# Deeper tile ring and more group-1 rows sent ahead in the expert tile pipeline of the conditional MoE kernel

A Trainium2 kernel in raw Bass, reviewed for correctness before it was run.

## The reference

~~~python
import numpy as np
import jax
import jax.numpy as jnp
def _softmax(x, axis=-1):
    return jax.nn.softmax(x, axis=axis)
def _gelu(x):
    return jax.nn.gelu(x, approximate=True)
def _silu(x):
    return jax.nn.silu(x)
def _sigmoid(x):
    return jax.nn.sigmoid(x)
def _layernorm(x, axis=-1, eps=1e-05):
    m = jnp.mean(x, axis=axis, keepdims=True)
    v = jnp.var(x, axis=axis, keepdims=True)
    return (x - m) / jnp.sqrt(v + eps)
def _scatter_add(tgt, idx, src, axis=0):
    return tgt.at[idx].add(src)
def _segment_sum(src, seg, n):
    return jax.ops.segment_sum(src, seg, n)
kernel_name = 'mk_cond_seq_d1_seqx_r8_09b598'
def setup_inputs(seed: int=0):
    np.random.seed(seed)
    _w = jnp.asarray
    def _rec_inputs():
        import jax
        import jax.numpy as jnp
        _rk = jax.random.key(seed)
        x = -0.0002928 + 1 * jax.random.normal(jax.random.fold_in(_rk, 1), (128, 32, 128), jnp.float32)
        _lenS = 32 - jax.random.randint(jax.random.fold_in(_rk, 7), (128,), 0, max(1, 32 // 4) + 1, jnp.int32)
        _lenS2 = 32 - jax.random.randint(jax.random.fold_in(_rk, 8), (128,), 0, max(1, 32 // 4) + 1, jnp.int32)
        itok_B_6_14 = jax.random.randint(jax.random.fold_in(_rk, 11), (128,), 6, 15, jnp.int32)
        return (x, itok_B_6_14)
    x, itok_B_6_14 = _rec_inputs()
    def _L0_cond_setup():
        import jax, jax.numpy as jnp
        import numpy as np
        D = 128
        E = 8
        FF = 512
        TOPK = 2
        S = 32
        SE = 64
        SH = 128
        B, T = (2, 256)
        def _forward(x, subject_ids, ln_g, ln_b, subj_emb, hyp_w1, hyp_b1, hyp_w2, hyp_b2, sty_w1, sty_b1, sty_w2, sty_b2, router_w, exp_w1, exp_b1, exp_w2, exp_b2):
            mu = x.mean(-1, keepdims=True)
            var = x.var(-1, keepdims=True)
            h = (x - mu) * jax.lax.rsqrt(var + 1e-05) * ln_g + ln_b
            m_t = h.mean(1, keepdims=True)
            v_t = h.var(1, keepdims=True)
            h_norm = (h - m_t) * jax.lax.rsqrt(v_t + 1e-08)
            se = subj_emb[subject_ids]
            hyp = jax.nn.relu(se @ hyp_w1 + hyp_b1) @ hyp_w2 + hyp_b2
            sty = jax.nn.relu(hyp @ sty_w1 + sty_b1) @ sty_w2 + sty_b2
            gamma, beta = jnp.split(sty, 2, axis=-1)
            gamma = jax.nn.softplus(gamma) + 1e-08
            h = h_norm * gamma[:, None, :] + beta[:, None, :]
            h_flat = h.reshape(-1, D)
            probs = jax.nn.softmax(h_flat @ router_w, axis=-1)
            gates, idx = jax.lax.top_k(probs, TOPK)
            gates = gates / gates.sum(-1, keepdims=True)
            N = h_flat.shape[0]
            combine = jnp.zeros((N, E), h_flat.dtype).at[jnp.arange(N)[:, None], idx].add(gates)
            hid = jax.nn.relu(jnp.einsum('nd,edf->nef', h_flat, exp_w1) + exp_b1)
            eout = jnp.einsum('nef,efd->ned', hid, exp_w2) + exp_b2
            y = jnp.einsum('ned,ne->nd', eout, combine)
            return x + y.reshape(x.shape)
        key = jax.random.key(seed)
        ks = jax.random.split(key, 16)
        n = lambda k, sh, s=0.02: jax.random.normal(k, sh, dtype=jnp.float32) * s
        return {'x': jax.random.normal(ks[0], (B, T, D), dtype=jnp.float32), 'subject_ids': jax.random.randint(ks[1], (B,), 0, S), 'ln_g': jnp.ones((D,), jnp.float32), 'ln_b': jnp.zeros((D,), jnp.float32), 'subj_emb': n(ks[2], (S, SE)), 'hyp_w1': n(ks[3], (SE, SH), 1.0 / np.sqrt(SE)), 'hyp_b1': jnp.zeros((SH,), jnp.float32), 'hyp_w2': n(ks[4], (SH, SH), 1.0 / np.sqrt(SH)), 'hyp_b2': jnp.zeros((SH,), jnp.float32), 'sty_w1': n(ks[5], (SH, SH // 2), 1.0 / np.sqrt(SH)), 'sty_b1': jnp.zeros((SH // 2,), jnp.float32), 'sty_w2': n(ks[6], (SH // 2, 2 * D), 1.0 / np.sqrt(SH // 2)), 'sty_b2': jnp.zeros((2 * D,), jnp.float32), 'router_w': n(ks[7], (D, E), 1.0 / np.sqrt(D)), 'exp_w1': n(ks[8], (E, D, FF), 1.0 / np.sqrt(D)), 'exp_b1': jnp.zeros((E, FF), jnp.float32), 'exp_w2': n(ks[9], (E, FF, D), 1.0 / np.sqrt(FF)), 'exp_b2': jnp.zeros((E, D), jnp.float32)}
    _L0_cond_all = _L0_cond_setup()
    _L0_cond_in = {k: v for k, v in _L0_cond_all.items() if k in ('ln_g', 'ln_b', 'subj_emb', 'hyp_w1', 'hyp_b1', 'hyp_w2', 'hyp_b2', 'sty_w1', 'sty_b1', 'sty_w2', 'sty_b2', 'router_w', 'exp_w1', 'exp_b1', 'exp_w2', 'exp_b2')}
    del _L0_cond_all
    return {'x': x, 'itok_B_6_14': itok_B_6_14, 'L0_cond_ln_g': _L0_cond_in['ln_g'], 'L0_cond_ln_b': _L0_cond_in['ln_b'], 'L0_cond_subj_emb': _L0_cond_in['subj_emb'], 'L0_cond_hyp_w1': _L0_cond_in['hyp_w1'], 'L0_cond_hyp_b1': _L0_cond_in['hyp_b1'], 'L0_cond_hyp_w2': _L0_cond_in['hyp_w2'], 'L0_cond_hyp_b2': _L0_cond_in['hyp_b2'], 'L0_cond_sty_w1': _L0_cond_in['sty_w1'], 'L0_cond_sty_b1': _L0_cond_in['sty_b1'], 'L0_cond_sty_w2': _L0_cond_in['sty_w2'], 'L0_cond_sty_b2': _L0_cond_in['sty_b2'], 'L0_cond_router_w': _L0_cond_in['router_w'], 'L0_cond_exp_w1': _L0_cond_in['exp_w1'], 'L0_cond_exp_b1': _L0_cond_in['exp_b1'], 'L0_cond_exp_w2': _L0_cond_in['exp_w2'], 'L0_cond_exp_b2': _L0_cond_in['exp_b2']}
def reference(x, itok_B_6_14, L0_cond_ln_g, L0_cond_ln_b, L0_cond_subj_emb, L0_cond_hyp_w1, L0_cond_hyp_b1, L0_cond_hyp_w2, L0_cond_hyp_b2, L0_cond_sty_w1, L0_cond_sty_b1, L0_cond_sty_w2, L0_cond_sty_b2, L0_cond_router_w, L0_cond_exp_w1, L0_cond_exp_b1, L0_cond_exp_w2, L0_cond_exp_b2):
    import jax
    import jax.numpy as jnp
    def _L0_cond_ref(x, subject_ids, ln_g, ln_b, subj_emb, hyp_w1, hyp_b1, hyp_w2, hyp_b2, sty_w1, sty_b1, sty_w2, sty_b2, router_w, exp_w1, exp_b1, exp_w2, exp_b2):
        import jax, jax.numpy as jnp
        import numpy as np
        D = 128
        E = 8
        FF = 512
        TOPK = 2
        S = 32
        SE = 64
        SH = 128
        B, T = (2, 256)
        def _forward(x, subject_ids, ln_g, ln_b, subj_emb, hyp_w1, hyp_b1, hyp_w2, hyp_b2, sty_w1, sty_b1, sty_w2, sty_b2, router_w, exp_w1, exp_b1, exp_w2, exp_b2):
            mu = x.mean(-1, keepdims=True)
            var = x.var(-1, keepdims=True)
            h = (x - mu) * jax.lax.rsqrt(var + 1e-05) * ln_g + ln_b
            m_t = h.mean(1, keepdims=True)
            v_t = h.var(1, keepdims=True)
            h_norm = (h - m_t) * jax.lax.rsqrt(v_t + 1e-08)
            se = subj_emb[subject_ids]
            hyp = jax.nn.relu(se @ hyp_w1 + hyp_b1) @ hyp_w2 + hyp_b2
            sty = jax.nn.relu(hyp @ sty_w1 + sty_b1) @ sty_w2 + sty_b2
            gamma, beta = jnp.split(sty, 2, axis=-1)
            gamma = jax.nn.softplus(gamma) + 1e-08
            h = h_norm * gamma[:, None, :] + beta[:, None, :]
            h_flat = h.reshape(-1, D)
            probs = jax.nn.softmax(h_flat @ router_w, axis=-1)
            gates, idx = jax.lax.top_k(probs, TOPK)
            gates = gates / gates.sum(-1, keepdims=True)
            N = h_flat.shape[0]
            combine = jnp.zeros((N, E), h_flat.dtype).at[jnp.arange(N)[:, None], idx].add(gates)
            hid = jax.nn.relu(jnp.einsum('nd,edf->nef', h_flat, exp_w1) + exp_b1)
            eout = jnp.einsum('nef,efd->ned', hid, exp_w2) + exp_b2
            y = jnp.einsum('ned,ne->nd', eout, combine)
            return x + y.reshape(x.shape)
        return _forward(x, subject_ids, ln_g, ln_b, subj_emb, hyp_w1, hyp_b1, hyp_w2, hyp_b2, sty_w1, sty_b1, sty_w2, sty_b2, router_w, exp_w1, exp_b1, exp_w2, exp_b2)
    x = _L0_cond_ref(x, itok_B_6_14, L0_cond_ln_g, L0_cond_ln_b, L0_cond_subj_emb, L0_cond_hyp_w1, L0_cond_hyp_b1, L0_cond_hyp_w2, L0_cond_hyp_b2, L0_cond_sty_w1, L0_cond_sty_b1, L0_cond_sty_w2, L0_cond_sty_b2, L0_cond_router_w, L0_cond_exp_w1, L0_cond_exp_b1, L0_cond_exp_w2, L0_cond_exp_b2)
    return x
_drawn_inputs = setup_inputs
def setup_inputs(seed=0):
    import zlib
    import numpy as np
    out = dict(_drawn_inputs(seed))
    spreads = {'L0_cond_ln_g': (1.0, 0.2),
     'L0_cond_ln_b': (0.0, 0.1),
     'L0_cond_hyp_b1': (0.0, 0.1),
     'L0_cond_hyp_b2': (0.0, 0.1),
     'L0_cond_sty_b1': (0.0, 0.1),
     'L0_cond_sty_b2': (0.0, 0.1),
     'L0_cond_exp_b1': (0.0, 0.1),
     'L0_cond_exp_b2': (0.0, 0.1)}
    factors = {}
    for name, (base, spread) in spreads.items():
        noise = np.random.default_rng([zlib.crc32(name.encode()), seed]).standard_normal(out[name].shape)
        drawn = base * np.exp(spread * noise) if base else spread * noise
        out[name] = jnp.asarray(drawn.astype(out[name].dtype))
    for name, factor in factors.items():
        out[name] = (out[name] * factor).astype(out[name].dtype)
    return out
~~~

## The kernel before

This version passed the check below.

~~~python
import concourse.bass as bass
from concourse import mybir
from contextlib import ExitStack
B, T, D = 128, 32, 128
E, FF = 8, 512
SE, SH, S2 = 64, 128, 64
P = 128
FC = FF // P
TOPK = 2
GROUP_T = (12, 20)
GROUPS = len(GROUP_T)
T0 = (0, 12, 32)
LOAD_T = 8
CHUNK = 4
NCH = T // CHUNK
ROW = D + 2
MIN_TILES = [TOPK * n * B // P for n in GROUP_T]
TILES = [m + E - 1 for m in MIN_TILES]
NT = sum(TILES)
REGION = [n * B + P for n in GROUP_T]
GROUP_ROWS = [E * r + (E - 1) * P for r in REGION]
GROUP_AT = [0, GROUP_ROWS[0]]
TABLE_ROWS = sum(GROUP_ROWS)
AHEAD = 10
SPREAD = TILES[0] - 6
MEAN_PE, VAR_PE = 5, 5
NOWHERE = 1 << 20
RING = 8
EPS_LN, EPS_IN, EPS_SP = 1e-5, 1e-8, 1e-8
BIG = 1e30
def later(i, n):
    return i >= n if isinstance(i, int) else True
def is_tile(i):
    return 0 <= i < NT if isinstance(i, int) else True
def each_tile(eng, n_tiles, step):
    for k in range(RING):
        step(0, k)
    with eng.Fori(1, NT // RING, 1) as turn:
        for k in range(RING):
            step(turn, k)
    for i in range(NT // RING * RING, n_tiles):
        step(i // RING, i % RING)
def conditional_moe_kernel(nc, x, ids, ln_g, ln_b, subj_emb, hyp_w1, hyp_b1, hyp_w2, hyp_b2,
                           sty_w1, sty_b1, sty_w2, sty_b2, router_w, exp_w1, exp_b1, exp_w2, exp_b2, out):
    fp32, i32 = mybir.dt.float32, mybir.dt.int32
    ALU, ACT, AX = mybir.AluOpType, mybir.ActivationFunctionType, mybir.AxisListType
    ctx = ExitStack()
    with ctx:
        def sb(name, shape, dt=fp32):
            return ctx.enter_context(nc.sbuf_tensor(name, shape, dt))
        def sem(name):
            return ctx.enter_context(nc.semaphore(name))
        rows = nc.dram_tensor("rows", [TABLE_ROWS, ROW], fp32, kind="Internal").ap()
        results = nc.dram_tensor("results", [TOPK * B * T, D], fp32, kind="Internal").ap()
        X = sb("X", [P, T, D])
        Z = sb("Z", [P, T, D])
        Q = sb("Q", [P, T, D])
        H = sb("H", [P, T, ROW])
        W1 = sb("W1", [P, E * FF])
        W2 = sb("W2", [P, E * FC * D])
        b1raw = sb("b1raw", [E * FC, P])
        B1 = sb("B1", [P, E * FC])
        B2 = sb("B2", [P, E * D])
        ident = sb("ident", [P, P])
        lower = sb("lower", [P, P])
        ones = sb("ones", [P, max(GROUP_T) * E])
        filling = sb("filling", [P, ROW])
        idx = sb("idx", [P, 1], i32)
        se = sb("se", [P, SE])
        seT = sb("seT", [SE, P])
        hyp1T = sb("hyp1T", [SH, P])
        hyp2T = sb("hyp2T", [SH, P])
        sty1T = sb("sty1T", [S2, P])
        w_hyp1 = sb("w_hyp1", [SE, SH])
        w_hyp2 = sb("w_hyp2", [SH, SH])
        w_sty1 = sb("w_sty1", [SH, S2])
        w_sty2 = sb("w_sty2", [S2, 2 * D])
        b_hyp1 = sb("b_hyp1", [SH, 1])
        b_hyp2 = sb("b_hyp2", [SH, 1])
        b_sty1 = sb("b_sty1", [S2, 1])
        b_sty2 = sb("b_sty2", [1, 2 * D])
        w_router = sb("w_router", [D, E])
        gB = sb("gB", [P, D])
        bB = sb("bB", [P, D])
        stats = sb("stats", [P, T, 6])
        st = sb("st", [P, 6, T])
        gam = sb("gam", [P, 4, D])
        co = sb("co", [P, 10, D])
        mk = sb("mk", [P, TOPK, T * E])
        rt = sb("rt", [P, 6, T * E])
        rs = sb("rs", [P, 12, T])
        gate = sb("gate", [P, TOPK, T])
        tie = sb("tie", [P, E])
        tie_i = sb("tie_i", [P, E], i32)
        both = sb("both", [P, E * T])
        scan = sb("scan", [P, GROUPS + E * T])
        cnt = sb("cnt", [P, 4, GROUPS * E])
        first = sb("first", [P, GROUPS * E])
        first_i = sb("first_i", [P, GROUPS * E], i32)
        place = sb("place", [P, TOPK, T], i32)
        tt = sb("tt", [1, 6, GROUPS * E])
        tt_i = sb("tt_i", [1, 2, GROUPS * E], i32)
        tw = sb("tw", [1, 2, max(TILES) * E])
        at = sb("at", [1, max(TILES)])
        at_i = sb("at_i", [1, max(TILES)], i32)
        tn = sb("tn", [1, 4, max(TILES)])
        row_of = sb("row_of", [1, NT], i32)
        bias_of = sb("bias_of", [1, NT], i32)
        expert_of = sb("expert_of", [1, NT], i32)
        fill_at = sb("fill_at", [1, GROUPS * E], i32)
        tile_in = sb("tile_in", [P, RING, ROW])
        hT = sb("hT", [P, 2, P])
        w1_tile = sb("w1_tile", [P, 2, FF])
        hid = sb("hid", [P, 2, FC, P])
        y = sb("y", [P, RING, D])
        ps = ctx.enter_context(nc.psum_tensor("ps", [P, 8, 512], fp32))
        pSeT, pHyp1, pHyp2, pSty1 = ps[0:SE, 0, 0:P], ps[0:SH, 0, P:2 * P], ps[0:SH, 0, 2 * P:3 * P], ps[0:S2, 0, 3 * P:4 * P]
        pSty = ps[:, 1, 0:2 * D]
        pMean, pVar = ps[:, 2, :], ps[:, 3, :]
        pLogit = ps[:, 1, 2 * D:2 * D + T * E]
        pCount = ps[:, 0, 0:2 * GROUPS * E]
        pHT = [ps[:, 4 + n, :] for n in range(4)]
        pHid = [ps[:, 2 * n:2 * n + 2, 0:2 * P].rearrange("p b (c r) -> p b c r", r=P) for n in range(2)]
        pB1 = ps[:, 0, P:P + E * FC]
        pTile, pY = [ps[:, 4 + n, 0:P] for n in range(2)], [ps[:, 6 + n, 0:D] for n in range(2)]
        x_in = [sem(f"x_in{c}") for c in range(T // LOAD_T)]
        ids_in, se_in, style_in, norm_in = sem("ids_in"), sem("se_in"), sem("style_in"), sem("norm_in")
        w1_in, w2_in, b1_in, b2_in = sem("w1_in"), sem("w2_in"), sem("b1_in"), sem("b2_in")
        ident_ready, consts = sem("ident_ready"), sem("consts")
        pool_step, dve_step, act_step = sem("pool_step"), sem("dve_step"), sem("act_step")
        seT_ps, seT_sb, hyp1_ps, hyp1_sb, hyp2_ps, hyp2_sb, sty1_ps, sty1_sb, sty_ps = (
            sem(n) for n in ("seT_ps", "seT_sb", "hyp1_ps", "hyp1_sb", "hyp2_ps", "hyp2_sb", "sty1_ps", "sty1_sb", "sty_ps"))
        gamma_ln = sem("gamma_ln")
        var_ready, sd_ready, rsd_ready, z_ready, z_act, mean_ps = (
            sem(n) for n in ("var_ready", "sd_ready", "rsd_ready", "z_ready", "z_act", "mean_ps"))
        zc_ready, sq_ready, var_ps, vt_ready, sdt_ready = (
            sem(n) for n in ("zc_ready", "sq_ready", "var_ps", "vt_ready", "sdt_ready"))
        h_ready, hT_ps, hT_sb, logit_ps = sem("h_ready"), sem("hT_ps"), sem("hT_sb"), sem("logit_ps")
        d_ready, exp_ready, runs_ready, count_ps = sem("d_ready"), sem("exp_ready"), sem("runs_ready"), sem("count_ps")
        second_ready = sem("second_ready")
        place_ready, gate_ready, fill_ready, tiles_ready = (
            sem(n) for n in ("place_ready", "gate_ready", "fill_ready", "tiles_ready"))
        b1_ps, b1_sb = sem("b1_ps"), sem("b1_sb")
        sent = [[sem(f"sent{c}_{k}") for k in range(TOPK)] for c in range(NCH)]
        filled = [sem(f"filled{g}") for g in range(GROUPS)]
        loaded = [sem(f"loaded{n}") for n in range(RING)]
        returned = [sem(f"returned{n}") for n in range(RING)]
        to_return = sem("to_return")
        tile_ps, tile_sb, hid_ps, hid_sb, y_ps, y_sum, y_sb = (
            sem(n) for n in ("tile_ps", "tile_sb", "hid_ps", "hid_sb", "y_ps", "y_sum", "y_sb"))
        to_bias = sem("to_bias")
        back_in = [[sem(f"back{c}_{k}") for k in range(TOPK)] for c in range(NCH)]
        sum_ready, out_early, out_ready, out_done = (
            sem(n) for n in ("sum_ready", "out_early", "out_ready", "out_done"))
        block = ctx.enter_context(nc.Block())
        def tiles_left(n):
            return 16 * n
        chunks_of = [range(T0[g] // CHUNK, T0[g + 1] // CHUNK) for g in range(GROUPS)]
        res = results.rearrange("(k b t) d -> k b t d", k=TOPK, b=B)
        @block.sync
        def _(sp):
            for c in range(T // LOAD_T):
                t = slice(c * LOAD_T, (c + 1) * LOAD_T)
                sp.dma_start(X[:, t, :], x[:, t, :]).then_inc(x_in[c], 16)
            sp.wait_ge(style_in, 16 * 8)
            sp.wait_ge(se_in, 16)
            sp.dma_start(W1[:, :].rearrange("d (e f) -> d e f", e=E), exp_w1.rearrange("e d f -> d e f")).then_inc(w1_in, 16)
            sp.dma_start(b1raw[:, :], exp_b1.rearrange("e (c p) -> (e c) p", p=P)).then_inc(b1_in, 16)
            sp.dma_start(B2[:, :], exp_b2.rearrange("(a e) d -> a (e d)", a=1).to_broadcast([P, E * D])).then_inc(b2_in, 16)
            sp.dma_start(W2[:, :].rearrange("p (n d) -> p n d", d=D), exp_w2.rearrange("e (c p) d -> p (e c) d", p=P)).then_inc(w2_in, 16)
            sp.wait_ge(consts, 1)
            for g in range(GROUPS):
                r = GROUP_AT[g] + E * REGION[g]
                sp.dma_start(rows[r:r + (E - 1) * P, :].rearrange("(n p) w -> p n w", p=P),
                             filling[:, :].rearrange("p (a w) -> p a w", a=1).to_broadcast([P, E - 1, ROW])).then_inc(filled[g], 16)
            def fill(g):
                sp.wait_ge(fill_ready, g + 1)
                for e in range(E):
                    j = g * E + e
                    r = sp.value_load(fill_at[0:1, j:j + 1], min_val=0, max_val=TABLE_ROWS - P)
                    sp.dma_start(rows[bass.ds(r, P), :], filling[:, :]).then_inc(filled[g], 16)
            fill(0)
            fill(1)
            def load(turn, k):
                i = turn * RING + k
                r = sp.value_load(row_of[0:1, bass.ds(i, 1)], min_val=0, max_val=TABLE_ROWS - P)
                if later(turn, 1):
                    sp.wait_ge(returned[k], tiles_left(turn))
                sp.dma_start(tile_in[:, k, :], rows[bass.ds(r, P), :]).then_inc(loaded[k], 16)
            def loads(first, last):
                lo, hi = max(-(-first // RING), 1), last // RING
                for i in range(first, min(lo * RING, last)):
                    load(i // RING, i % RING)
                if hi > lo:
                    with sp.Fori(lo, hi, 1) as turn:
                        for k in range(RING):
                            load(turn, k)
                for i in range(max(hi, lo) * RING, last):
                    load(i // RING, i % RING)
            def group_written(g):
                for c in chunks_of[g]:
                    for k in range(TOPK):
                        sp.wait_ge(sent[c][k], 16 * CHUNK)
                sp.wait_ge(filled[g], 16 * (E + 1))
            def results_back(g):
                for c in chunks_of[g]:
                    t = slice(c * CHUNK, (c + 1) * CHUNK)
                    sp.dma_start(Z[:, t, :], res[0][:, t, :]).then_inc(back_in[c][0], 16)
                    sp.dma_start(Q[:, t, :], res[1][:, t, :]).then_inc(back_in[c][1], 16)
            def put_out(c):
                t = slice(c * CHUNK, (c + 1) * CHUNK)
                sp.dma_start(out[:, t, :], X[:, t, :]).then_inc(out_done, 16)
            sp.wait_ge(tiles_ready, 1)
            group_written(0)
            loads(0, TILES[0])
            sp.wait_ge(tiles_ready, 2)
            group_written(1)
            early = NT // RING * RING - 2 * RING
            loads(TILES[0], early)
            for n in range(RING):
                sp.wait_ge(returned[n], tiles_left(len(range(n, TILES[0], RING))))
            results_back(0)
            loads(early, NT)
            for n, c in enumerate(chunks_of[0]):
                sp.wait_ge(out_early, n + 1)
                put_out(c)
            for n in range(RING):
                sp.wait_ge(returned[n], tiles_left(len(range(n, NT, RING))))
            results_back(1)
            for n, c in enumerate(chunks_of[1]):
                sp.wait_ge(out_ready, n + 1)
                put_out(c)
            sp.wait_ge(out_done, 16 * NCH)
        @block.gpsimd
        def _(pool):
            steps = [0]
            def settle(ins):
                steps[0] += 1
                ins.then_inc(pool_step, 1)
                pool.wait_ge(pool_step, steps[0])
            settle(pool.memset(ident[:, :], 0.0))
            pool.affine_select(out=ident[:, :], in_=ident[:, :], compare_op=ALU.not_equal, fill=1.0,
                               base=0, pattern=[[-1, P]], channel_multiplier=1).then_inc(ident_ready, 1)
            pool.memset(ones[:, :], 1.0).then_inc(ident_ready, 1)
            pool.wait_ge(ids_in, 16)
            pool.indirect_dma_start(out=se[:, :], out_offset=None, in_=subj_emb[:, :],
                                    in_offset=bass.IndirectOffsetOnAxis(ap=idx[:, 0:1], axis=0)).then_inc(se_in, 16)
            pool.memset(lower[:, :], 1.0)
            pool.memset(scan[:, :], 0.0)
            settle(pool.memset(filling[:, :], 0.0))
            pool.iota(filling[:, D + 1:D + 2].bitcast(i32), [[0, 1]], base=NOWHERE, channel_multiplier=0)
            pool.affine_select(out=lower[:, :], in_=lower[:, :], compare_op=ALU.is_gt, fill=0.0,
                               base=0, pattern=[[1, P]], channel_multiplier=-1)
            pool.iota(at_i[:, :], [[P, max(TILES)]], base=0, channel_multiplier=0)
            for g in range(GROUPS):
                pool.iota(first_i[:, g * E:(g + 1) * E], [[REGION[g], E]], base=GROUP_AT[g] - 1, channel_multiplier=0)
            settle(pool.iota(tie_i[:, :], [[-1, E]], base=E, channel_multiplier=0))
            pool.tensor_copy(at[:, :], at_i[:, :])
            pool.tensor_copy(first[:, :], first_i[:, :])
            pool.tensor_copy(tie[:, :], tie_i[:, :]).then_inc(consts, 1)
            settle(pool.iota(H[:, :, D + 1:D + 2].bitcast(i32), [[1, T], [0, 1]], base=0, channel_multiplier=T))
            def send(t, k):
                pool.indirect_dma_start(out=rows[:, :], out_offset=bass.IndirectOffsetOnAxis(ap=place[:, k, t:t + 1], axis=0),
                                        in_=H[:, t, :], in_offset=None).then_inc(sent[t // CHUNK][k], 16)
            def turn_over(c):
                pool.wait_ge(sent[c][0], 16 * CHUNK)
                t = slice(c * CHUNK, (c + 1) * CHUNK)
                pool.iota(H[:, t, D + 1:D + 2].bitcast(i32), [[1, CHUNK], [0, 1]], base=B * T + c * CHUNK, channel_multiplier=T)
                settle(pool.tensor_copy(H[:, t, D:D + 1], gate[:, 1, t].rearrange("p (t a) -> p t a", a=1)))
            def sends(g, which):
                n = GROUP_T[g]
                for s in which:
                    k, t = s // n, T0[g] + s % n
                    if s == 0:
                        pool.wait_ge(h_ready, T0[g + 1] // CHUNK)
                        pool.wait_ge(place_ready, 2 * g + 2)
                        pool.wait_ge(gate_ready, g + 1)
                    if k == 1 and t % CHUNK == 0:
                        turn_over(t // CHUNK)
                    send(t, k)
            limit = pool.to_reg(TOPK * B * T - 1)
            def give_back(turn, k):
                i = turn * RING + k
                pool.wait_ge(y_sb, i + 1)
                if not isinstance(i, int):
                    pool.sem_inc(to_return, 1)
                pool.indirect_dma_start(out=results[:, :],
                                        out_offset=bass.IndirectOffsetOnAxis(ap=tile_in[:, k, D + 1:D + 2].bitcast(i32), axis=0),
                                        in_=y[:, k, :], in_offset=None,
                                        bounds_check=limit, oob_is_err=False).then_inc(returned[k], 16)
            sends(0, range(TOPK * GROUP_T[0]))
            sends(1, range(AHEAD))
            left = TOPK * GROUP_T[1] - AHEAD
            for i in range(TILES[0]):
                give_back(i // RING, i % RING)
                done, now = (left * min(a, SPREAD) // SPREAD for a in (i, i + 1))
                sends(1, range(AHEAD + done, AHEAD + now))
            for i in range(TILES[0], -(-TILES[0] // RING) * RING):
                give_back(i // RING, i % RING)
            last_turns = (NT // RING - 1) * RING
            with pool.Fori(-(-TILES[0] // RING), NT // RING - 1, 1) as turn:
                for k in range(RING):
                    give_back(turn, k)
            for i in range(last_turns, NT):
                give_back(i // RING, i % RING)
                n, which = divmod(i - last_turns - 4, 2)
                if 0 <= n < len(chunks_of[0]):
                    c = chunks_of[0][n]
                    t = slice(c * CHUNK, (c + 1) * CHUNK)
                    if which == 0:
                        pool.wait_ge(back_in[c][0], 16)
                        pool.wait_ge(back_in[c][1], 16)
                        settle(pool.tensor_tensor(Z[:, t, :], Z[:, t, :], Q[:, t, :], ALU.add))
                    else:
                        pool.tensor_tensor(X[:, t, :], X[:, t, :], Z[:, t, :], ALU.add).then_inc(out_early, 1)
        @block.scalar
        def _(act):
            act.dma_start(idx[:, :], ids.rearrange("(b a) -> b a", a=1)).then_inc(ids_in, 16)
            act.dma_start(w_hyp1[:, :], hyp_w1).then_inc(style_in, 16)
            act.dma_start(w_hyp2[:, :], hyp_w2).then_inc(style_in, 16)
            act.dma_start(w_sty1[:, :], sty_w1).then_inc(style_in, 16)
            act.dma_start(w_sty2[:, :], sty_w2).then_inc(style_in, 16)
            act.dma_start(b_hyp1[:, :], hyp_b1.rearrange("(b a) -> b a", a=1)).then_inc(style_in, 16)
            act.dma_start(b_hyp2[:, :], hyp_b2.rearrange("(b a) -> b a", a=1)).then_inc(style_in, 16)
            act.dma_start(b_sty1[:, :], sty_b1.rearrange("(b a) -> b a", a=1)).then_inc(style_in, 16)
            act.dma_start(b_sty2[:, :], sty_b2.rearrange("(a b) -> a b", a=1)).then_inc(style_in, 16)
            act.dma_start(w_router[:, :], router_w).then_inc(norm_in, 16)
            act.dma_start(gB[:, :], ln_g.rearrange("(a b) -> a b", a=1).to_broadcast([P, D])).then_inc(norm_in, 16)
            act.dma_start(bB[:, :], ln_b.rearrange("(a b) -> a b", a=1).to_broadcast([P, D])).then_inc(norm_in, 16)
            def layer_sd(c):
                t = slice(c * LOAD_T, (c + 1) * LOAD_T)
                act.wait_ge(var_ready, c + 1)
                act.activation(st[:, 2, t], st[:, 1, t], ACT.Sqrt).then_inc(sd_ready, 1)
            def layer_norm(c):
                act.wait_ge(rsd_ready, c + 1)
                for t in range(c * LOAD_T + LOAD_T // 2, (c + 1) * LOAD_T):
                    last = act.activation(Z[:, t, :], X[:, t, :], ACT.Identity, scale=st[:, 3, t:t + 1], bias=st[:, 5, t:t + 1])
                last.then_inc(z_act, 1)
            layer_sd(0)
            act.wait_ge(style_in, 16 * 8)
            act.wait_ge(hyp1_ps, 1)
            act.activation(hyp1T[:, :], pHyp1, ACT.Relu, bias=b_hyp1[:, :]).then_inc(hyp1_sb, 1)
            layer_sd(1)
            layer_norm(0)
            act.wait_ge(hyp2_ps, 1)
            act.activation(hyp2T[:, :], pHyp2, ACT.Identity, bias=b_hyp2[:, :]).then_inc(hyp2_sb, 1)
            layer_sd(2)
            layer_norm(1)
            act.wait_ge(sty1_ps, 1)
            act.activation(sty1T[:, :], pSty1, ACT.Relu, bias=b_sty1[:, :]).then_inc(sty1_sb, 1)
            layer_sd(3)
            layer_norm(2)
            layer_norm(3)
            act.wait_ge(sty_ps, 1)
            act.activation(gam[:, 0, :], pSty[:, 0:D], ACT.Abs).then_inc(act_step, 1)
            act.wait_ge(act_step, 1)
            act.activation(gam[:, 1, :], gam[:, 0, :], ACT.Exp, scale=-1.0).then_inc(act_step, 1)
            act.wait_ge(act_step, 2)
            act.activation(gam[:, 2, :], gam[:, 1, :], ACT.Ln, bias=1.0).then_inc(gamma_ln, 1)
            for n in range(NCH):
                act.wait_ge(zc_ready, n + 1)
                act.activation(Q[:, 4 * n:4 * n + 4, :], Q[:, 4 * n:4 * n + 4, :], ACT.Square).then_inc(sq_ready, 1)
            act.wait_ge(vt_ready, 1)
            act.activation(co[:, 3, :], co[:, 2, :], ACT.Sqrt).then_inc(sdt_ready, 1)
            def turned_out(g):
                for n in chunks_of[g]:
                    act.wait_ge(hT_ps, n + 1)
                    act.activation(Q[:, 4 * n:4 * n + 4, :], pHT[n % 4].rearrange("p (t d) -> p t d", d=P), ACT.Copy).then_inc(hT_sb, 1)
            def exponentials(g):
                te = slice(T0[g] * E, T0[g + 1] * E)
                t = slice(T0[g], T0[g + 1])
                act.wait_ge(d_ready, g + 1)
                act.activation(rt[:, 1, te], rt[:, 0, te], ACT.Exp)
                act.wait_ge(second_ready, g + 1)
                act.activation(rs[:, 8, t], rs[:, 2, t], ACT.Exp).then_inc(exp_ready, 1)
            act.wait_ge(var_ps, 1)
            act.wait_ge(vt_ready, 1)
            act.wait_ge(b1_ps, 1)
            act.activation(B1[:, :], pB1, ACT.Copy).then_inc(b1_sb, 1)
            turned_out(0)
            exponentials(0)
            turned_out(1)
            exponentials(1)
            act.wait_ge(tiles_ready, GROUPS)
            act.wait_ge(b1_sb, 1)
            def step(turn, k):
                i = turn * RING + k
                if is_tile(i - 1):
                    b = act.value_load(bias_of[0:1, bass.ds(i - 1, 1)], min_val=0, max_val=(E - 1) * FC)
                    if later(i, 3):
                        act.wait_ge(y_ps, i - 2)
                    for c in range(FC):
                        if c % 2 == 0:
                            act.wait_ge(hid_ps, 2 * i - 1 + c // 2)
                            act.sem_inc(to_bias, 1)
                        last = act.activation(hid[:, (k - 1) % 2, c, :], pHid[(k - 1) % 2][:, c // 2, c % 2, :], ACT.Relu, bias=B1[:, bass.ds(b + c, 1)])
                    last.then_inc(hid_sb, 1)
                if is_tile(i - 3):
                    m = (k - 3) % RING
                    act.wait_ge(y_sum, i - 2)
                    act.activation(y[:, m, :], y[:, m, :], ACT.Copy, scale=tile_in[:, m, D:D + 1]).then_inc(y_sb, 1)
            each_tile(act, NT + 3, step)
        @block.vector
        def _(dve):
            steps = [0]
            def settle(ins):
                steps[0] += 1
                ins.then_inc(dve_step, 1)
                dve.wait_ge(dve_step, steps[0])
            def over_t(ap, n):
                return ap.rearrange("p (a d) -> p a d", a=1).to_broadcast([P, n, D])
            def over_e(ap, n):
                return ap.rearrange("p (t a) -> p t a", a=1).to_broadcast([P, n, E])
            V = nc.vector
            MEAN, VAR, SD, RSD, TMP, MRSD = range(6)
            def layer_stats(c):
                dve.wait_ge(x_in[c], 16)
                for t in range(c * LOAD_T, (c + 1) * LOAD_T):
                    last = V.bn_stats(stats[:, t, :], X[:, t, :])
                settle(last)
                t = slice(c * LOAD_T, (c + 1) * LOAD_T)
                me, mo, ve, vo = (stats[:, t, n] for n in (1, 4, 2, 5))
                V.tensor_tensor(st[:, MEAN, t], me, mo, ALU.add)
                V.tensor_tensor(st[:, VAR, t], ve, vo, ALU.add)
                settle(V.tensor_tensor(st[:, TMP, t], me, mo, ALU.subtract))
                V.tensor_scalar(st[:, MEAN, t], st[:, MEAN, t], 0.5, None, ALU.mult)
                V.tensor_scalar(st[:, VAR, t], st[:, VAR, t], 1.0 / D, EPS_LN, ALU.mult, ALU.add)
                settle(V.scalar_tensor_tensor(st[:, TMP, t], st[:, TMP, t], 0.25, st[:, TMP, t], ALU.mult, ALU.mult))
                V.tensor_tensor(st[:, VAR, t], st[:, VAR, t], st[:, TMP, t], ALU.add).then_inc(var_ready, 1)
            def layer_norm(c):
                t = slice(c * LOAD_T, (c + 1) * LOAD_T)
                dve.wait_ge(sd_ready, c + 1)
                settle(V.reciprocal(st[:, RSD, t], st[:, SD, t]))
                V.scalar_tensor_tensor(st[:, MRSD, t], st[:, MEAN, t], -1.0, st[:, RSD, t], ALU.mult, ALU.mult).then_inc(rsd_ready, 1)
                for t in range(c * LOAD_T, c * LOAD_T + LOAD_T // 2):
                    last = V.tensor_scalar(Z[:, t, :], X[:, t, :], st[:, MEAN, t:t + 1], st[:, RSD, t:t + 1], ALU.subtract, ALU.mult)
                last.then_inc(z_ready, 1)
            for c in range(T // LOAD_T + 1):
                if c < T // LOAD_T:
                    layer_stats(c)
                if c == 0:
                    dve.wait_ge(seT_ps, 1)
                    V.tensor_copy(seT[:, :], pSeT).then_inc(seT_sb, 1)
                if c >= 1:
                    layer_norm(c - 1)
            MZ, VZ, VT, SDT, RT, GG, MT, G2, A, C = range(10)
            dve.wait_ge(norm_in, 16 * 3)
            V.tensor_tensor(co[:, G2, :], gB[:, :], gB[:, :], ALU.mult)
            dve.wait_ge(z_act, T // LOAD_T)
            dve.wait_ge(z_ready, T // LOAD_T)
            V.tensor_reduce(co[:, RT, :], Z[:, 4 * MEAN_PE:, :].rearrange("p t d -> p d t"), AX.X, ALU.add)
            dve.wait_ge(mean_ps, 1)
            settle(V.tensor_reduce(co[:, MZ, :], pMean.rearrange("p (t d) -> p d t", d=D), AX.X, ALU.add))
            settle(V.tensor_tensor(co[:, MZ, :], co[:, MZ, :], co[:, RT, :], ALU.add))
            settle(V.tensor_scalar(co[:, MZ, :], co[:, MZ, :], 1.0 / T, None, ALU.mult))
            for n in range(NCH):
                V.tensor_tensor(Q[:, 4 * n:4 * n + 4, :], Z[:, 4 * n:4 * n + 4, :], over_t(co[:, MZ, :], 4), ALU.subtract).then_inc(zc_ready, 1)
            dve.wait_ge(gamma_ln, 1)
            settle(V.scalar_tensor_tensor(gam[:, 3, :], pSty[:, 0:D], 0.0, gam[:, 2, :], ALU.max, ALU.add))
            settle(V.tensor_scalar(gam[:, 3, :], gam[:, 3, :], EPS_SP, None, ALU.add))
            V.tensor_tensor(co[:, GG, :], gB[:, :], gam[:, 3, :], ALU.mult)
            settle(V.tensor_tensor(co[:, MT, :], co[:, MZ, :], gB[:, :], ALU.mult))
            settle(V.tensor_tensor(co[:, MT, :], co[:, MT, :], bB[:, :], ALU.add))
            settle(V.tensor_tensor(co[:, MT, :], bB[:, :], co[:, MT, :], ALU.subtract))
            V.tensor_tensor(co[:, MT, :], co[:, MT, :], gam[:, 3, :], ALU.mult)
            dve.wait_ge(sq_ready, NCH)
            V.tensor_reduce(co[:, RT, :], Q[:, 4 * VAR_PE:, :].rearrange("p t d -> p d t"), AX.X, ALU.add)
            dve.wait_ge(var_ps, 1)
            settle(V.tensor_reduce(co[:, VZ, :], pVar.rearrange("p (t d) -> p d t", d=D), AX.X, ALU.add))
            settle(V.tensor_tensor(co[:, VZ, :], co[:, VZ, :], co[:, RT, :], ALU.add))
            settle(V.scalar_tensor_tensor(co[:, VT, :], co[:, VZ, :], 1.0 / T, co[:, G2, :], ALU.mult, ALU.mult))
            V.tensor_scalar(co[:, VT, :], co[:, VT, :], EPS_IN, None, ALU.add).then_inc(vt_ready, 1)
            dve.wait_ge(sdt_ready, 1)
            settle(V.reciprocal(co[:, RT, :], co[:, SDT, :]))
            V.tensor_tensor(co[:, A, :], co[:, GG, :], co[:, RT, :], ALU.mult)
            settle(V.tensor_tensor(co[:, C, :], co[:, MT, :], co[:, RT, :], ALU.mult))
            settle(V.tensor_tensor(co[:, C, :], co[:, C, :], pSty[:, D:2 * D], ALU.add))
            def make_h(n):
                t = slice(4 * n, 4 * n + 4)
                settle(V.tensor_tensor(H[:, t, 0:D], Z[:, t, :], over_t(co[:, A, :], 4), ALU.mult))
                V.tensor_tensor(H[:, t, 0:D], H[:, t, 0:D], over_t(co[:, C, :], 4), ALU.add).then_inc(h_ready, 1)
            D0, EX, S0, D1, GE, S1 = range(6)
            def route(g):
                n, ts = GROUP_T[g], slice(T0[g], T0[g + 1])
                cols = slice(T0[g] * E, T0[g + 1] * E)
                te = lambda ap: ap[:, cols].rearrange("p (t e) -> p t e", e=E)
                e_t = lambda ap: ap.rearrange("p (e t) -> p t e", e=E)
                tie_bc = tie[:, :].rearrange("p (a e) -> p a e", a=1).to_broadcast([P, n, E])
                J = slice(g * E, (g + 1) * E)
                dve.wait_ge(logit_ps, g + 1)
                settle(V.tensor_reduce(rs[:, 0, ts], te(pLogit), AX.X, ALU.max))
                V.tensor_tensor(te(rt[:, D0, :]), te(pLogit), over_e(rs[:, 0, ts], n), ALU.subtract).then_inc(d_ready, 1)
                dve.wait_ge(d_ready, g + 1)
                settle(V.scalar_tensor_tensor(te(rt[:, S0, :]), te(rt[:, D0, :]), 0.0, tie_bc, ALU.is_ge, ALU.mult))
                settle(V.tensor_reduce(rs[:, 1, ts], te(rt[:, S0, :]), AX.X, ALU.max))
                settle(V.tensor_tensor(te(mk[:, 0, :]), te(rt[:, S0, :]), over_e(rs[:, 1, ts], n), ALU.is_equal))
                settle(V.scalar_tensor_tensor(rt[:, D1, cols], mk[:, 0, cols], -BIG, rt[:, D0, cols], ALU.mult, ALU.add))
                V.tensor_reduce(rs[:, 2, ts], te(rt[:, D1, :]), AX.X, ALU.max).then_inc(second_ready, 1)
                dve.wait_ge(second_ready, g + 1)
                settle(V.tensor_tensor(te(rt[:, GE, :]), te(rt[:, D1, :]), over_e(rs[:, 2, ts], n), ALU.is_ge))
                settle(V.tensor_tensor(te(rt[:, GE, :]), te(rt[:, GE, :]), tie_bc, ALU.mult))
                settle(V.tensor_reduce(rs[:, 3, ts], te(rt[:, GE, :]), AX.X, ALU.max))
                settle(V.tensor_tensor(te(mk[:, 1, :]), te(rt[:, GE, :]), over_e(rs[:, 3, ts], n), ALU.is_equal))
                both_g = both[:, cols]
                s0 = g + T0[g] * E
                scan_g = scan[:, s0 + 1:s0 + 1 + n * E]
                settle(V.tensor_tensor(e_t(both_g), te(mk[:, 0, :]), te(mk[:, 1, :]), ALU.add))
                settle(V.tensor_tensor_scan(scan_g, ones[:, 0:n * E], both_g, 0.0, ALU.mult, ALU.add))
                ends, starts = scan[:, s0 + n:s0 + n * E + 1:n], scan[:, s0:s0 + n * (E - 1) + 1:n]
                V.tensor_tensor(cnt[:, 0, J], ends, starts, ALU.subtract).then_inc(runs_ready, 1)
                V.tensor_tensor(cnt[:, 1, J], first[:, J], starts, ALU.subtract)
                dve.wait_ge(exp_ready, g + 1)
                settle(V.tensor_reduce(rs[:, 4, ts], te(rt[:, EX, :]), AX.X, ALU.add))
                settle(V.reciprocal(rs[:, 5, ts], rs[:, 4, ts]))
                settle(V.tensor_tensor(rs[:, 6, ts], rs[:, 8, ts], rs[:, 5, ts], ALU.mult))
                settle(V.tensor_tensor(rs[:, 7, ts], rs[:, 5, ts], rs[:, 6, ts], ALU.add))
                dve.wait_ge(count_ps, g + 1)
                V.tensor_tensor(cnt[:, 2, J], cnt[:, 1, J], pCount[:, J], ALU.add)
                settle(V.reciprocal(rs[:, 9, ts], rs[:, 7, ts]))
                V.tensor_tensor(gate[:, 1, ts], rs[:, 6, ts], rs[:, 9, ts], ALU.mult)
                V.tensor_tensor(H[:, ts, D], rs[:, 5, ts], rs[:, 9, ts], ALU.mult).then_inc(gate_ready, 1)
                settle(V.tensor_tensor(both_g.rearrange("p (j t) -> p j t", t=n), scan_g.rearrange("p (j t) -> p j t", t=n),
                                       cnt[:, 2, J].rearrange("p (j a) -> p j a", a=1).to_broadcast([P, E, n]), ALU.add))
                V.tensor_tensor(te(rt[:, S0, :]), e_t(both_g), te(mk[:, 0, :]), ALU.mult)
                settle(V.tensor_tensor(te(rt[:, S1, :]), e_t(both_g), te(mk[:, 1, :]), ALU.mult))
                V.tensor_reduce(rs[:, 10, ts], te(rt[:, S0, :]), AX.X, ALU.add)
                settle(V.tensor_reduce(rs[:, 11, ts], te(rt[:, S1, :]), AX.X, ALU.add))
                V.tensor_copy(place[:, 0, ts], rs[:, 10, ts]).then_inc(place_ready, 1)
                V.tensor_copy(place[:, 1, ts], rs[:, 11, ts]).then_inc(place_ready, 1)
            def list_tiles(g):
                J = slice(g * E, (g + 1) * E)
                total = pCount[0:1, GROUPS * E + g * E:GROUPS * E + (g + 1) * E]
                settle(V.scalar_tensor_tensor(tt[:, 5, J], first[0:1, J], 1.0, total, ALU.add, ALU.add))
                V.tensor_copy(fill_at[:, J], tt[:, 5, J]).then_inc(fill_ready, 1)
                settle(V.tensor_scalar(tt[:, 0, J], total, float(P - 1), None, ALU.add))
                settle(V.tensor_copy(tt_i[:, 0, J], tt[:, 0, J]))
                settle(V.tensor_scalar(tt_i[:, 1, J], tt_i[:, 0, J], P.bit_length() - 1, P.bit_length() - 1,
                                       ALU.logical_shift_right, ALU.logical_shift_left))
                settle(V.tensor_copy(tt[:, 2, J], tt_i[:, 1, J]))
                V.tensor_scalar(tt[:, 4, J], tt[:, 2, J], -1.0, float(REGION[g]), ALU.mult, ALU.add)
                settle(V.tensor_tensor_scan(tt[:, 3, J], ones[0:1, 0:E], tt[:, 2, J], 0.0, ALU.mult, ALU.add))
                z = slice(g * E + E - 1, g * E + E)
                settle(V.scalar_tensor_tensor(tt[:, 4, z], tt[:, 3, z], float(-P * MIN_TILES[g]), tt[:, 4, z], ALU.add, ALU.add))
                m = TILES[g]
                ie = lambda ap: ap[:, 0:m * E].rearrange("p (i e) -> p i e", e=E)
                per_tile = at[:, 0:m].rearrange("p (i a) -> p i a", a=1).to_broadcast([1, m, E])
                per_expert = lambda a: tt[:, a, J].rearrange("p (a e) -> p a e", a=1).to_broadcast([1, m, E])
                settle(V.tensor_tensor(ie(tw[:, 0, :]), per_tile, per_expert(3), ALU.is_ge))
                settle(V.tensor_tensor(ie(tw[:, 1, :]), ie(tw[:, 0, :]), per_expert(4), ALU.mult))
                V.tensor_reduce(tn[:, 0, 0:m], ie(tw[:, 0, :]), AX.X, ALU.add)
                settle(V.tensor_reduce(tn[:, 1, 0:m], ie(tw[:, 1, :]), AX.X, ALU.add))
                tiles = slice(sum(TILES[:g]), sum(TILES[:g + 1]))
                V.tensor_scalar(tn[:, 2, 0:m], tn[:, 0, 0:m], float(E - 1), float(FF), ALU.min, ALU.mult)
                settle(V.scalar_tensor_tensor(tn[:, 3, 0:m], tn[:, 1, 0:m], float(GROUP_AT[g]), at[:, 0:m], ALU.add, ALU.add))
                V.tensor_scalar(bias_of[:, tiles], tn[:, 2, 0:m], float(FC) / FF, None, ALU.mult)
                V.tensor_scalar(expert_of[:, tiles], tn[:, 2, 0:m], 1.0, None, ALU.mult)
                V.tensor_copy(row_of[:, tiles], tn[:, 3, 0:m]).then_inc(tiles_ready, 1)
                dve.wait_ge(tiles_ready, g + 1)
            dve.wait_ge(consts, 1)
            ahead = T0[1] // CHUNK + 2
            for n in range(ahead):
                make_h(n)
            route(0)
            for n in range(ahead, NCH):
                make_h(n)
            list_tiles(0)
            route(1)
            list_tiles(1)
            dve.wait_ge(w1_in, 16)
            dve.wait_ge(b2_in, 16)
            def step(turn, k):
                i = turn * RING + k
                if is_tile(i):
                    w = dve.value_load(expert_of[0:1, bass.ds(i, 1)], min_val=0, max_val=(E - 1) * FF)
                    dve.wait_ge(tile_ps, i + 1)
                    if later(i, 2):
                        dve.wait_ge(hid_ps, 2 * i - 2)
                    V.tensor_copy(hT[:, k % 2, :], pTile[k % 2])
                    V.tensor_copy(w1_tile[:, k % 2, :], W1[:, bass.ds(w, FF)]).then_inc(tile_sb, 1)
                if is_tile(i - 2):
                    m = (k - 2) % RING
                    w = dve.value_load(expert_of[0:1, bass.ds(i - 2, 1)], min_val=0, max_val=(E - 1) * FF)
                    dve.wait_ge(y_ps, i - 1)
                    V.tensor_tensor(y[:, m, :], pY[m % 2], B2[:, bass.ds(w // FC, D)], ALU.add).then_inc(y_sum, 1)
            each_tile(dve, NT + 2, step)
            for c in chunks_of[1]:
                t = slice(c * CHUNK, (c + 1) * CHUNK)
                dve.wait_ge(back_in[c][0], 16)
                dve.wait_ge(back_in[c][1], 16)
                settle(V.tensor_tensor(Z[:, t, :], Z[:, t, :], Q[:, t, :], ALU.add))
                V.tensor_tensor(X[:, t, :], X[:, t, :], Z[:, t, :], ALU.add).then_inc(out_ready, 1)
        @block.tensor
        def _(pe):
            mm = nc.tensor.matmul
            pe.wait_ge(ident_ready, 2)
            pe.wait_ge(se_in, 16)
            nc.tensor.transpose(pSeT, se[:, :], ident[:, :]).then_inc(seT_ps, 1)
            pe.wait_ge(style_in, 16 * 8)
            pe.wait_ge(seT_sb, 1)
            mm(pHyp1, w_hyp1[:, :], seT[:, :], start=True, stop=True).then_inc(hyp1_ps, 1)
            def sum_z(n):
                pe.wait_ge(z_act if n % 2 else z_ready, n // 2 + 1)
                return mm(pMean, ident[:, :], Z[:, 4 * n:4 * n + 4, :].rearrange("p t d -> p (t d)"), start=(n == 0), stop=(n == MEAN_PE - 1))
            pe.wait_ge(hyp1_sb, 1)
            mm(pHyp2, w_hyp2[:, :], hyp1T[:, :], start=True, stop=True).then_inc(hyp2_ps, 1)
            sum_z(0)
            pe.wait_ge(hyp2_sb, 1)
            mm(pSty1, w_sty1[:, :], hyp2T[:, :], start=True, stop=True).then_inc(sty1_ps, 1)
            for n in range(1, MEAN_PE):
                last = sum_z(n)
            last.then_inc(mean_ps, 1)
            pe.wait_ge(sty1_sb, 1)
            mm(pSty, sty1T[:, :], w_sty2[:, :], start=True, stop=False)
            mm(pSty, ones[0:1, 0:P], b_sty2[:, :], start=False, stop=True).then_inc(sty_ps, 1)
            for n in range(VAR_PE):
                pe.wait_ge(sq_ready, n + 1)
                last = mm(pVar, ident[:, :], Q[:, 4 * n:4 * n + 4, :].rearrange("p t d -> p (t d)"), start=(n == 0), stop=(n == VAR_PE - 1))
            last.then_inc(var_ps, 1)
            pe.wait_ge(b1_in, 16)
            nc.tensor.transpose(pB1, b1raw[:, :], ident[0:E * FC, 0:E * FC]).then_inc(b1_ps, 1)
            def turn_h(n):
                pe.wait_ge(h_ready, n + 1)
                if n >= 4:
                    pe.wait_ge(hT_sb, n - 3)
                for a in range(4):
                    last = nc.tensor.transpose(pHT[n % 4][:, a * P:(a + 1) * P], H[:, 4 * n + a, 0:D], ident[:, :])
                last.then_inc(hT_ps, 1)
            def logits(n):
                pe.wait_ge(hT_sb, n + 1)
                for t in range(4 * n, 4 * n + 4):
                    last = mm(pLogit[:, t * E:(t + 1) * E], Q[:, t, :], w_router[:, :], start=True, stop=True)
                return last
            pe.wait_ge(consts, 1)
            pe.wait_ge(b1_sb, 1)
            def counts(g):
                pe.wait_ge(runs_ready, g + 1)
                mm(pCount[:, g * E:(g + 1) * E], lower[:, :], cnt[:, 0, g * E:(g + 1) * E], start=True, stop=True)
                mm(pCount[:, (GROUPS + g) * E:(GROUPS + g + 1) * E], ones[:, 0:P], cnt[:, 0, g * E:(g + 1) * E],
                   start=True, stop=True).then_inc(count_ps, 1)
            pe.wait_ge(norm_in, 16 * 3)
            for g in range(GROUPS):
                for n in chunks_of[g]:
                    turn_h(n)
                    if n > chunks_of[g][0]:
                        logits(n - 1)
                logits(chunks_of[g][-1]).then_inc(logit_ps, 1)
                counts(g)
            pe.wait_ge(tiles_ready, GROUPS)
            pe.wait_ge(hT_sb, NCH)
            pe.wait_ge(w2_in, 16)
            def weights_of(i):
                return pe.value_load(expert_of[0:1, bass.ds(i, 1)], min_val=0, max_val=(E - 1) * FF)
            def turn_rows(turn, k):
                i = turn * RING + k
                if later(i, 2):
                    pe.wait_ge(tile_sb, i - 1)
                pe.wait_ge(loaded[k], 16 * (turn + 1))
                nc.tensor.transpose(pTile[k % 2], tile_in[:, k, 0:D], ident[:, :]).then_inc(tile_ps, 1)
            def first_product(i, k):
                if later(i, 2):
                    pe.wait_ge(hid_sb, i - 1)
                pe.wait_ge(tile_sb, i + 1)
                for c in range(FC):
                    last = mm(pHid[k % 2][:, c // 2, c % 2, :], w1_tile[:, k % 2, c * P:(c + 1) * P], hT[:, k % 2, :], start=True, stop=True)
                    if c % 2 == 1:
                        last.then_inc(hid_ps, 1)
            def second_product(i, k, w):
                if later(i, 2):
                    pe.wait_ge(y_sum, i - 1)
                pe.wait_ge(hid_sb, i + 1)
                for c in range(FC):
                    last = mm(pY[k % 2], hid[:, k % 2, c, :], W2[:, bass.ds(w + c * D, D)], start=(c == 0), stop=(c == FC - 1))
                last.then_inc(y_ps, 1)
            def step(turn, k):
                i = turn * RING + k
                if is_tile(i):
                    turn_rows(turn, k)
                if is_tile(i - 1):
                    first_product(i - 1, k - 1)
                if is_tile(i - 2):
                    second_product(i - 2, k - 2, weights_of(i - 2))
            each_tile(pe, NT + 2, step)
_INS = ['x', 'itok_B_6_14', 'L0_cond_ln_g', 'L0_cond_ln_b', 'L0_cond_subj_emb', 'L0_cond_hyp_w1', 'L0_cond_hyp_b1',
        'L0_cond_hyp_w2', 'L0_cond_hyp_b2', 'L0_cond_sty_w1', 'L0_cond_sty_b1', 'L0_cond_sty_w2', 'L0_cond_sty_b2',
        'L0_cond_router_w', 'L0_cond_exp_w1', 'L0_cond_exp_b1', 'L0_cond_exp_w2', 'L0_cond_exp_b2']
def kernel(**inputs):
    import numpy as _np
    import concourse.bacc as _bacc
    from concourse import mybir as _mybir
    from concourse.bass_utils import run_bass_kernel_spmd as _run
    nc = _bacc.Bacc("TRN2", target_bir_lowering=False, num_devices=1)
    arrays, args = {}, []
    for name in _INS:
        a = _np.ascontiguousarray(inputs[name])
        arrays[f"in_{name}_dram"] = a
        args.append(nc.dram_tensor(f"in_{name}_dram", a.shape, _mybir.dt.from_np(a.dtype), kind="ExternalInput").ap())
    args.append(nc.dram_tensor("out_0_dram", (B, T, D), _mybir.dt.float32, kind="ExternalOutput").ap())
    conditional_moe_kernel(nc, *args)
    r = _run(nc, [arrays], core_ids=[0])
    return r.results[0]["out_0_dram"]
~~~

## The change

The expert stage streams 78 tiles of 128 gathered rows through a ring of `tile_in` and `y` slots shared by the loading queue, three compute engines and the scatter back. Raising `RING` from 8 to 12 lets more loads and returns be in flight, so DMA latency is better hidden. Raising `AHEAD` from 10 to 16 issues more of group 1's row sends before the first tile has to be given back. Loop bounds, slot indices and semaphore targets all follow from the two constants.

~~~diff
--- before.py
+++ after.py
@@ -20,13 +20,13 @@
 REGION = [n * B + P for n in GROUP_T]
 GROUP_ROWS = [E * r + (E - 1) * P for r in REGION]
 GROUP_AT = [0, GROUP_ROWS[0]]
 TABLE_ROWS = sum(GROUP_ROWS)
-AHEAD = 10
+AHEAD = 16
 SPREAD = TILES[0] - 6
 MEAN_PE, VAR_PE = 5, 5
 NOWHERE = 1 << 20
-RING = 8
+RING = 12
 EPS_LN, EPS_IN, EPS_SP = 1e-5, 1e-8, 1e-8
 BIG = 1e30
 def later(i, n):
     return i >= n if isinstance(i, int) else True
~~~

## The check

The check is the build for the chip, then a run in the instruction-level simulator with its race detector on. The run must end, and the outputs must be finite and agree with the reference within bounds. The ways it can end:

A. it passes
B. a data race: two accesses to the same memory (SBUF, PSUM or DRAM) that nothing orders, a PSUM bank conflict among them
C. a semaphore race: a wait that different increments can meet, or an increment or clear that is not ordered with a wait and can change what the wait sees
D. deadlock or hang: instructions wait on each other for ever, whether the build finds the cycle, the simulator stops, or the run times out
E. NaN or inf turns up in an output or on the way
F. wrong values: finite, but they differ from the reference by more than the check allows
G. a read of memory that was never written or still holds another tile's data, or an access out of bounds
H. the build refuses the kernel: no space, an operand or instruction that the hardware rules do not allow, or a check of the builder such as low-precision accumulation
I. the chip stops the program with an error

## The review, before the run

**Loop coverage.** `NT` is 31 + 47 = 78 and `NT // RING` becomes 6. `each_tile` runs turn 0 statically, turns 1–5 in the loop (tiles 12–71), then i = 72 up to 77 plus two or three drain steps.
- `loads(0, 31)` gives 0–11 static, one trip for 12–23, then 24–30.
- `early` = 72 − 24 = 48. `loads(31, 48)` gives 31–35 and one trip for 36–47. `loads(48, 78)` gives two trips for 48–71, then 72–77.
- Pool gives back 0–30, then 31–35, `Fori(3, 5)` for 36–59, and 60–77.

Every tile appears once on each engine. Single-trip loops are new but ordinary.

**Parity and slots.** Double buffers use `k % 2` in place of tile parity, which needs an even `RING`; 12 is even. Wrapped slots agree: at i = 72, DVE's `(k - 2) % RING` is 10 = 70 % 12, and ACT's `(k - 3) % RING` is 9 = 69 % 12.

**`tile_in` and `y` reuse.** Load j waits `sp.wait_ge(returned[k], tiles_left(turn))`, so the slot's earlier scatter has finished reading `y` and the index column. The later write of `y` follows through `loaded`, `tile_ps`, `tile_sb`, `hid_ps`, `hid_sb` and `y_ps`. This chain holds for any depth. Only one load and one return per slot can be in flight, so counts of 16 from different DMAs cannot mix. The Trainium skill's "DMA: Bandwidth & Descriptors" warns that two in-flight DMAs on one semaphore can satisfy a wait early; that does not arise here.

**PSUM.** `pTile`, `pHid` and `pY` remain two deep, guarded by `tile_sb`, `hid_sb` and `y_sum` at distance two. `RING` does not enter those waits.

**Early read-back of group 0.** `results_back(0)` now follows load 47 instead of load 55. The turn-3 loads waited for `returned[k] >= 48`, so tiles 0–35 are back, which covers group 0's tiles 0–30. The explicit waits ask for 48 on slots 0–6 and 32 on slots 7–11, both already met. Group 1 returns still in flight write rows with t ≥ 12, disjoint from what is read; the old version had the same overlap. `Z` and `Q` are free because SP has passed `tiles_ready` at 2, which follows `logit_ps`.

**Pool additions.** `last_turns` is 60, so the three chunk additions fall at i = 64–69. Pool waits on `back_in` at i = 64, and SP issued those DMAs before load 48, so there is no cycle. The `out_early` target of 3 is reached.

**`AHEAD`.** `left` is 40 − 16 = 24, `SPREAD` is 25, and `24 * min(a, 25) // 25` reaches 24 at a = 25, so all 40 sends go out exactly once. The first 16 are all k = 0 with t = 12–27, so `turn_over` is not touched early. `turn_over(3)` comes at s = 20, after its four k = 0 sends, and waits for all 64 counts.

**Deadlock.** SP blocks in `group_written(1)` after load 30, and load 30 needs tile 18 returned. The last group 1 send follows `give_back(24)`, which needs only load 24. No wait points back at SP.

**Space.** `tile_in` grows to 6240 bytes per partition and `y` to 6144. The total is about 161 KB per partition, against about 208 KiB usable in the Trainium skill's "SBUF — State Buffer". Named semaphores rise from 116 to 124.

**Dynamic addresses.** `turn * RING + k` peaks at 71 inside loops, below 78. The multiply is now by 12, not a power of two, and the loop bodies hold 12 steps, so register use may rise. `value_load` results are consumed within a step or two, so live ranges stay short.

**Numerics.** The arithmetic, its order and its dtypes are unchanged.

**Least trusted place.** The longer unrolled loop bodies and their register expressions, together with the eight extra semaphores: a build limit there cannot be excluded from the text alone. Next is the moved `results_back(0)`, which the counts above close.

Chances: A 90%, B 3%, C 1%, D 2%, E 0.5%, F 1%, G 0.5%, H 2%, I 0%.

Forecast: A

## The result

The version passed the check.

## An earlier try

An earlier version of this change deadlocked:

~~~text
DeadlockException: Deadlock detected!
simulate(): machine quiescent with 7 timeline(s) still parked — deadlock:
  core 0 I-1712: parked on SemWait { wait: SyncWait { sync_type: semaphore, id: 210, ant_name: Some("y_sb"), wait_mode: sem_ge_imm, wait_value: Some(30), wait_reg: None }, receive_overhead_ns: 8 }
  core 0 I-2588: parked on SemWait { wait: SyncWait { sync_type: semaphore, id: 206, ant_name: Some("hid_ps"), wait_mode: sem_ge_reg, wait_value: None, wait_reg: Some("Activation_tmp_2585") }, receive_overhead_ns: 4 }
  core 0 I-6959: parked on DeviceAcquire { device: Engine { engine: PE, component: WAIT_STAGE }, role: OTHER, parts: DeviceParts { mask: 65535, mode: 0 } }
  core 0 I-6959: parked on SemWait { wait: SyncWait { sync_type: semaphore, id: 171, ant_name: Some("loaded0"), wait_mode: sem_ge_reg, wait_value: None, wait_reg: Some("PE_tmp_6956") }, receive_overhead_ns: 29 }
  core 0 I-6961: parked on DeviceAcquire { device: Engine { engine: PE, component: WAIT_STAGE }, role: OTHER, parts: DeviceParts { mask: 65535, mode: 0 } }
[cut]
~~~

From that version to this one:

~~~diff
--- before.py
+++ after.py
@@ -21,11 +21,11 @@
 GROUP_ROWS = [E * r + (E - 1) * P for r in REGION]
 GROUP_AT = [0, GROUP_ROWS[0]]
 TABLE_ROWS = sum(GROUP_ROWS)
-AHEAD = 10
+AHEAD = 16
 SPREAD = TILES[0] - 6
 MEAN_PE, VAR_PE = 5, 5
 NOWHERE = 1 << 20
-RING = 16
+RING = 12
 EPS_LN, EPS_IN, EPS_SP = 1e-5, 1e-8, 1e-8
 BIG = 1e30
 def later(i, n):
~~~

## Which parts matter

Each of these was run through the same check:

- the change without its part at lines 24 to 24 (from `AHEAD = 10`) of the kernel before: passed the check
- the change without its part at lines 28 to 28 (from `RING = 8`) of the kernel before: passed the check

## Why

**What decides it.** The earlier try had `AHEAD = 10` and `RING = 16` and deadlocked. The change without its `AHEAD` part, `AHEAD = 10` with `RING = 12`, passed. Between these two only `RING` differs, so the ring depth made the difference.

**The nearest edge.** SP places the group 0 read-back by `early = NT // RING * RING - 2 * RING`. After `loads(TILES[0], early)` it waits on `returned` for tiles 0–30, and only then continues with `loads(early, NT)`.

Returning a tile needs later tiles to be loaded. At step i, ACT runs the Relu of tile i − 1 before the scale of tile i − 3. The Relu needs `first_product(i - 1, k - 1)`, which PE reaches in its own step i only after `turn_rows(turn, k)` has waited for tile i. So returning tile j needs loads through j + 3, and tile 30 needs load 33. `early` must be at least 34.

| RING | `early` |
|---|---|
| 8 | 72 − 16 = 56 |
| 12 | 72 − 24 = 48 |
| 16 | 64 − 32 = 32 |

**The deadlock at 16.**
- SP issues loads through 31. In code order, the waits on `returned` come next and load 32 comes after them.
- Pool is in `give_back(29)`, parked on `y_sb` at 30, as printed.
- ACT raises `y_sb` for tile 29 at the end of its step 32. Ahead of that it waits on `hid_ps` for tile 31.
- PE's step 32 puts `turn_rows` of tile 32 before `first_product` of tile 31. Tile 32 is slot 0, and the printed wait is on `loaded0`.
- SP will not issue load 32 until tile 29 is returned. By this count it waits on `returned[13]`; no such line is among those printed.

**Why 12 holds.** Load 36 + k waits for `tiles_left(3)` = 48 on `returned[k]`. Once load 47 is issued, tiles 0–35 are back, so the explicit read-back waits are already met. Each ring reuse is also safe: load i waits for tile i − 12, which needs load i − 9, issued earlier.

**The second SP block.** `group_written(1)` follows load 30 and needs all 40 group 1 sends. With `SPREAD` 25 the last send follows `give_back(24)`, which needs load 27. The margin is three tiles. A `SPREAD` of 28 would use it up, and above 28 SP would block by this count (not run).

**Slot reuse.** A load overwrites `tile_in[:, k, :]` only after `sp.wait_ge(returned[k], tiles_left(turn))`. The earlier scatter has then read `y` and the index column. The next write of `y` comes after that load, through `y_ps`. The race detector found nothing.

**Parity.** `hT[:, k % 2, :]` and its companions use the slot number for tile parity, so `RING` must be even. An odd value would break the alternation at each ring boundary (not run).

**`AHEAD`.** `left` is 24, the spread ends at exactly 24, and all sends are issued once. The early 16 are all k = 0, t = 12–27, ahead of any group 1 `turn_over`. The change without its `RING` part (16 and 8) also passed, so neither part is needed by the other.

**Read-back overlap.** Group 1 tiles may still be scattering while `results_back(0)` reads. Their row numbers have t ≥ 12 and the read covers t < 12. Padding rows carry `NOWHERE`, which `bounds_check=limit` drops.

**Not settled.** No even depth between 12 and 16 was run, so the threshold of 34 rests on the code order. The runs also do not show whether the deeper ring is faster.

## On a chip

Twelve unrolled steps make each loop body longer than eight did, and the pass does not show whether the bodies still fit the instruction cache or whether the deeper ring saves time on a chip. This rests on the cache figures in the Trainium skill's "Advanced Engine Details and Errata" (256 instructions to a cache line, two lines) and on the code; no timing is shown.

## The review in hindsight

The forecast was right. The deciding step was the read-back count: "The turn-3 loads waited for `returned[k] >= 48`, so tiles 0–35 are back". That shows the waits before `results_back(0)` hold nothing up at 12, which is exactly where 16 failed.

One step was wrong though its conclusion stood: `give_back(24)`, "which needs only load 24". In ACT's `step` the Relu of tile i − 1 precedes the scale of tile i − 3, and in PE's `step` `turn_rows` of tile i precedes `first_product(i - 1, k - 1)`. So `give_back(24)` needs load 27, still below 30. By the review's rule, under which returning a tile needs only its own load, load 30 would be enough to return tile 30, and a ring of 16 would have looked safe.

The least trusted place was put on loop body size and semaphore count, with the moved `results_back(0)` next. `early`, which falls from 56 to 48 to 32 at depths 8, 12 and 16, deserved the first place more. The build had room even for 16, since that version reached the simulator.

## What to carry to other kernels

When a ring or pipeline depth changes, recompute every issue point derived from it, such as `early` here, and not only the slot reuse waits. For each queue that waits for tile j to come back, walk every engine's step order to find how many later tiles must be loaded first, and check that those loads come before the wait in that queue. Here the pipeline needs three tiles beyond the one returned: a depth of 16 left one and deadlocked, while 12 passed.
